# A change to a kernel

A Trainium2 kernel in raw Bass. Each change is traced through the code before it is run; then its result is given, and at the end why.

## The inputs

The reference program's inputs, by name, type and shape:

~~~text
L0_attn_hidden_states: float32 [1, 1024, 512]
L0_attn_wq: float32 [512, 512]
L0_attn_bq: float32 [512]
L0_attn_wk: float32 [512, 512]
L0_attn_bk: float32 [512]
L0_attn_wv: float32 [512, 512]
L0_attn_bv: float32 [512]
L0_attn_wl: float32 [512, 512]
L0_attn_bl: float32 [512]
L0_ffn_k0: bool [512, 512]
L0_ffn_s0: float32 []
L0_ffn_k1: bool [512, 512]
L0_ffn_s1: float32 []
L0_ffn_k2: bool [512, 512]
L0_ffn_s2: float32 []
L1_attn_Wq: float32 [512, 512]
L1_attn_Wk: float32 [512, 512]
L1_attn_Wv: float32 [512, 512]
L1_attn_Wo: float32 [512, 512]
L1_ffn_gate_w: float32 [16, 512]
L1_ffn_w_gate_up: float32 [16, 256, 512]
L1_ffn_w_down: float32 [16, 512, 128]
L1_ffn_shared_w_gate_up: float32 [1024, 512]
L1_ffn_shared_w_down: float32 [512, 512]
~~~

## The kernel

This version passes the check below. Parts that the changes do not touch are left out, as marked.

~~~python
from contextlib import ExitStack
import concourse.bass as bass
from concourse import mybir
F32 = mybir.dt.float32
F32R = mybir.dt.float32r
BF16 = mybir.dt.bfloat16
U8 = mybir.dt.uint8
U32 = mybir.dt.uint32
I32 = mybir.dt.int32
ALU = mybir.AluOpType
ACT = mybir.ActivationFunctionType
AX = mybir.AxisListType.X
P = 128
D = 512
DC = D // P
T = 1024 // P
G = 4
H = 32
HD = D // H
# ... lines 20 to 29 left out
BIG = 1e30
CH = 16
NCH = P // CH
AHEAD = 2
# ... lines 34 to 40 left out
        self.banks, self.full, self.free = banks, full, free
# ... lines 42 to 53 left out
    def take(self, engine, name):
        return self.filled(engine, name)
    def drained(self, engine, name):
        engine.wait_ge(self.free, self.number[name] + 1)
def build(nc, x, wq, wk, wv, bias, k0, k1, k2, s0, s1, s2, aq, ak, av, ao, gate, experts, shared,
          rope_c, factor_c, table_c, out, xs, ys):
    with ExitStack() as ctx:
        def sb(name, shape, dt):
            return ctx.enter_context(nc.sbuf_tensor(name, shape, dt))
        def sem(name):
            return ctx.enter_context(nc.semaphore(name))
        banks = [ctx.enter_context(nc.psum_tensor(f"bank{i}", [P, 512], F32)) for i in range(8)]
        X = sb("X", [P, T, D], F32)
        with nc.sbuf_tensor("WF", [P, 8 * DC * D], F32) as WF:
            pass
        W = sb("W", [P, 8, DC * D], F32R)
        XR = sb("XR", [P, 2 * DC * G * P], F32R)
        XT = XR[:, :].rearrange("p (a c n) -> p a c n", a=2, c=DC)
        with nc.sbuf_tensor("RPF", [P, 8192], F32) as RPF:
            pass
        RP = sb("RP", [P, 8192], F32R)
# ... lines 75 to 79 left out
        scales = sb("scales", [P, 3], F32)
# ... lines 81 to 83 left out
        mv = sb("mv", [P, T, 2], F32)
        std = sb("std", [P, T], F32)
        rstd = sb("rstd", [P, T], F32)
        offset = sb("offset", [P, T], F32)
        small = sb("small", [P, 4, CH], F32)
        hmax = sb("hmax", [P, H], F32)
        before = sb("before", [P, P], BF16)
# ... lines 91 to 96 left out
        with nc.sbuf_tensor("FP", [P, 18432], F32) as FP:
            pass
        with nc.sbuf_tensor("QS", [P, 18432], F32R) as QS:
# ... lines 100 to 111 left out
        sc = FP[:, 16384:17408].rearrange("p (b s t) -> p b s t", b=2, t=H)
# ... lines 113 to 124 stand in the diff
        rowf = FP[:, 4096:4608]
        rt = FP[:, 4608:5120]
        rh = FP[:, 17824:18336]
        parts_k = QS[:, 5120:6144].rearrange("p (a n) -> p a n", a=2)
# ... lines 129 to 132 left out
        co = FP[:, 13440:13952]
        mxT = QS[0:H, 17536:17792].rearrange("p (f q) -> p f q", q=P)
# ... lines 135 to 140 stand in the diff
                 for n in range(2)]
# ... lines 142 to 170 left out
        V = Ring(banks[0:2], sem("vbank_full"), sem("vbank_free"))
        A = Ring(banks[2:4], sem("abank_full"), sem("abank_free"))
        C = Ring(banks[4:6], sem("cbank_full"), sem("cbank_free"))
        S = Ring(banks[6:8], sem("sbank_full"), sem("sbank_free"))
        R = Ring(banks[6:8], sem("rbank_full"), sem("rbank_free"))
# ... lines 176 to 181 left out
        wc_in = [sem(f"wc_in{n}") for n in range(4)]
# ... lines 183 to 206 left out
        wo_split = sem("wo_split")
        k_ready = sem("k_ready")
        dve = sem("dve_step")
        act_step = sem("act_step")
# ... lines 211 to 215 left out
        x_ready = sem("x_ready")
        stats_ready = sem("stats_ready")
        offset_ready = sem("offset_ready")
        x_out = sem("x_out")
        std_ready = sem("std_ready")
        expd = sem("expd")
        pt_ready = sem("pt_ready")
        h_ready = sem("h_ready")
        rotated = sem("rotated")
# ... lines 225 to 231 stand in the diff
        kdiag_in = [sem(f"kdiag_in{n}") for n in range(3)]
        vdiag_in = [sem(f"vdiag_in{n}") for n in range(3)]
        ones_ready = sem("ones_ready")
# ... lines 235 to 247 left out
        def wsplit(n):
            return (W[:, 2 * n, :].rearrange("p (c n) -> p c n", c=DC), W[:, 2 * n + 1, :].rearrange("p (c n) -> p c n", c=DC))
# ... lines 250 to 266 left out
        def _(pe):
# ... lines 268 to 271 left out
            def split_terms(lhs, rhs):
                return [t for lh, ll, rh, rl in zip(*lhs, *rhs) for t in ((lh, rh), (lh, rl), (ll, rh))]
# ... lines 274 to 278 left out
            def tokens(j):
# ... lines 280 to 287 stand in the diff
                if at == 0:
                    pe.wait_ge(w_split, 1 + (0, 2, 1).index(n))
                    V.drained(pe, ("x", g * G + (G - 1 if (g, n) == (1, 2) else j)))
                    A.fill(pe, ("rows", g, n, j))
# ... lines 292 to 348 left out
            def contexts(g, *which):
                S.drained(pe, ("values", g, NCH - 1))
                for a in which:
                    b = V.fill(pe, ("context", g, a))
                    for m in range(4):
                        mm = nc.tensor.transpose(b[:, m * P:(m + 1) * P], cx[:, :, 4 * a + m], ident[:, :])
                    mm.then_inc(V.full, 1)
# ... lines 356 to 369 left out
            def last_layer(g, *which):
                pe.wait_ge(h_ready, (2 * g + 2) * DC)
                pe.wait_ge(k_ready, 1 + 2 * DC)
                ring = (V, A)[g]
                for j in which:
                    b = ring.fill(pe, ("ffn", g * G + j))
                    product(b[:, :], [(h2[g][:, a, c, j * P:(j + 1) * P], K[2][:, c, :]) for c in range(DC) for a in range(2)])\
                        .then_inc(ring.full, 1)
# ... lines 378 to 426 left out
            for c in range(NCH):
                if c + 2 < NCH:
# ... lines 429 to 434 stand in the diff
            def half(hh, rows):
                return slice(KS * hh, KS * hh + rows)
            def turn_x(t):
                pe.wait_ge(x_ready, T + t + 1)
                b = U.fill(pe, ("x2", t))
                for c in range(DC):
                    mm = nc.tensor.transpose(b[:, c * P:(c + 1) * P], X[:, t, c * P:(c + 1) * P], ident[:, :])
                mm.then_inc(U.full, 1)
            def part_of(ring, name, terms, at, count):
                b = ring.fill(pe, name) if at == 0 else ring.banks[ring.number[name] % len(ring.banks)]
                for n in range(at, at + count):
                    mm = nc.tensor.matmul(b[:, :], *terms[n], start=(n == 0), stop=(n == len(terms) - 1))
                if at + count == len(terms):
                    mm.then_inc(ring.full, 1)
            def project2(t, n, at=0, count=3 * DC):
# ... lines 450 to 456 stand in the diff
                for c in range(DC):
                    mm = nc.tensor.transpose(b[:, c * P:(c + 1) * P], rowf[:, c * P:(c + 1) * P], ident[:, :])
                mm.then_inc(U.full, 1)
# ... lines 460 to 463 left out
            def context_rows(ring, i, a):
# ... lines 465 to 468 left out
                mm.then_inc(ring.full, 1)
            def turn_context(ring, i):
                ring.drained(pe, ("context2", i, 1))
                b = ring.fill(pe, ("co", i))
                for c in range(DC):
                    mm = nc.tensor.transpose(b[:, c * P:(c + 1) * P], co[:, c * P:(c + 1) * P], ident[:, :])
                mm.then_inc(ring.full, 1)
            def output(turned, ring, i, at=0, count=3 * DC):
# ... lines 477 to 487 stand in the diff
                for m in range(2):
# ... lines 489 to 505 left out
            def weigh(i, pairs):
# ... lines 507 to 510 left out
                for u in range(2):
                    for w in range(nw):
                        for q in range(4):
                            h, hg, m = 8 * pairs + 4 * u + q, 2 * pairs + q % 2, 2 * u + q // 2
                            mm = nc.tensor.matmul(weighing[32 * q:32 * q + HD + 1, (h // 4 % 4) * P:(h // 4 % 4 + 1) * P],
                                                  vaug[:, (i - w) % 4, head(h), :], PT[hg % 4][:, w, m, :],
# ... lines 517 to 550 stand in the diff
                for s in range(8):
# ... lines 552 to 561 left out
                    if s == 2 and 2 <= t < T:
                        turn_rotated(t, 1)
                        project2(t, 2, 0, DC)
                    if s == 3 and 2 <= t < T:
                        project2(t, 2, DC, 2 * DC)
                        turn_rotated(t, 0)
# ... lines 568 to 581 stand in the diff
                    if s == 5 and r < T:
                        turn_maxima(r, 0)
                    if s == 5 and d >= 0:
                        output(U, R, d, 0, DC)
# ... lines 586 to 694 left out
        def _(sp):
# ... lines 696 to 718 left out
            sp.wait_ge(zeros_ready, 1)
            zero_slots(0, 16)
            load_kernel(1, k1)
            zero_slots(16, NB)
# ... lines 723 to 730 stand in the diff
            for c in range(NCH):
                if c == 0:
                    sp.wait_ge(diag_zero, 1)
                elif c == 2:
                    sp.wait_ge(diag_zero, 2)
                elif c >= 3:
                    C.filled(sp, ("scores", 1, c - 3))
                for j in range(G):
                    rows = slice(32 * j, 32 * j + HD)
                    sp.dma_start(kdiag[c % 3][rows, 512 * j:512 * j + 512].rearrange("p (g n) -> p g n", g=4),
                                 kT[rows].rearrange("p (g a) h -> p g (a h)", g=4)[:, :, P * c:P * c + P]).then_inc(kdiag_in[c % 3], 16)
            S.filled(sp, ("values", 1, NCH - 1))
            load_raw(1, av)
            def load_shared(e):
                if e >= 2:
                    sp.wait_ge(we_split, e - 1)
                sp.dma_start(wblock[e % 2], shared[e]).then_inc(shared_in[e % 2], 16)
# ... lines 748 to 754 stand in the diff
                    else:
                        U.drained(sp, ("turned", t, n))
                    sp.dma_start(relay[n][t % 2][blk], parts(t, n)[:, l, :].bitcast(F32)).then_inc(parts_out[n], 16)
# ... lines 758 to 765 stand in the diff
            load_shared(0)
            load_shared(1)
            sp.dma_start(gates.rearrange("p (c e) -> p c e", c=DC), gate.rearrange("(c p) e -> p c e", p=P)).then_inc(gate_in, 16)
            sp.dma_start(table, table_c).then_inc(gate_in, 16)
# ... lines 770 to 788 left out
        def _(v):
            steps = [0]
            def own(ins):
                ins.then_inc(dve, 1)
                steps[0] += 1
                v.wait_ge(dve, steps[0])
            def tt(o, a, b, op):
                return nc.vector.tensor_tensor(o, a, b, op)
# ... lines 797 to 800 left out
            def split_xt(name, parts):
                b = V.take(v, name)[:, :].rearrange("p (c n) -> p c n", c=DC)
                hi, lo = parts
                own(nc.vector.tensor_copy(hi, b))
                tt(lo, b, hi.bitcast(F32), ALU.subtract).then_inc(V.free, 1)
            highs = [0]
            def low_xt(name, parts):
# ... lines 808 to 811 left out
                tt(lo, b, hi.bitcast(F32), ALU.subtract).then_inc(V.free, 1)
# ... lines 813 to 824 stand in the diff
            def low_piece(m):
                n, q = (0, 2, 1)[m // 4], slice(m % 4 * D, m % 4 * D + D)
                v.wait_ge(w_high, 3 + m + 1)
                ins = tt(W[:, 2 * n + 1, q], raw_c[n][:, q], W[:, 2 * n, q].bitcast(F32), ALU.subtract)
                if m % 4 == 3:
                    ins.then_inc(w_split, 1)
                else:
                    ins.then_inc(dve, 1)
                    steps[0] += 1
            nc.vector.memset(epst[:, :], EPS).then_inc(small_ready, 1)
            def rows_biased(g, n, j):
# ... lines 836 to 838 left out
                if n == 2:
                    dst, turned = vrow[g][:, :, j, :], "p (h d) -> p d h"
                else:
                    dst, turned = (qrow, krow)[n][g][:, :, j, 0:HD], "p (h d) -> p h d"
# ... lines 843 to 875 left out
            def contexts_by_four(c):
# ... lines 877 to 879 left out
                tt(cx.rearrange("p (g a) d -> p a g d", g=4)[:, 4 * c:4 * c + 4], b[:, :, :, 0:HD],
                   r.broadcast_to([P, 4, 4, HD]), ALU.mult).then_inc(S.free, 1)
            def contexts(g, c):
                b = S.take(v, ("values", g, c))[:, 0:CH * HD].rearrange("p (s d) -> p s d", d=HD)
                tt(cx[:, c * CH:(c + 1) * CH, :], b,
                   small[:, 2 + c % 2, :].rearrange("p (s a) -> p s a", a=1).broadcast_to([P, CH, HD]), ALU.mult).then_inc(S.free, 1)
            def add_contexts(g, *which):
                for a in which:
# ... lines 888 to 906 stand in the diff
                    t = g * G + j
                    b = ring.take(v, ("ffn", t))
                    nc.vector.scalar_tensor_tensor(X[:, t, :], b[:, :], scales[:, 2:3], X[:, t, :], ALU.mult, ALU.add)\
# ... lines 910 to 916 stand in the diff
                        ins.then_inc(stats_ready, 1)
            def rates(tiles, batch):
                v.wait_ge(std_ready, batch + 1)
                own(nc.vector.reciprocal(rstd[:, tiles], std[:, tiles]))
                nc.vector.scalar_tensor_tensor(offset[:, tiles], mv[:, tiles, 0], -1.0, rstd[:, tiles], ALU.mult, ALU.mult)\
                    .then_inc(offset_ready, 1)
# ... lines 923 to 943 left out
            for c in range(NCH):
# ... lines 945 to 950 left out
                if c >= 1:
                    contexts(0, c - 1)
                if c == 2:
                    v.wait_ge(zeroed, 16 * ((NB + 3) // 4))
# ... lines 955 to 960 stand in the diff
                keys_out(V, 1, a)
            shift(1, 0)
            for c in range(NCH):
# ... lines 964 to 980 stand in the diff
                b = R.take(v, name)[:, :].rearrange("p (h d) -> p h d", d=HD)
# ... lines 982 to 992 left out
            def rope_sum(t, n):
                R.drained(v, ("qkv", t, n))
                if n == 0:
                    U.filled(v, ("turned", t, 1))
                elif t >= 1:
                    U.filled(v, ("turned", t - 1, 0))
                tt(rowf.rearrange("p (c x m) -> p c m x", c=4, m=4), rh.rearrange("p (c m x) -> p c m x", c=4, m=4),
                   rt.rearrange("p (c m x) -> p c m x", c=4, m=4), ALU.add).then_inc(rotated, 1)
            def parts_low(t, n):
                b = U.take(v, ("turned", t, n))
                v.wait_ge(parts_high, 2 * t + 2 - n)
                tt(parts(t, n)[:, 1, :], b[:, :], parts(t, n)[:, 0, :].bitcast(F32), ALU.subtract).then_inc(U.free, 1)
            def low_dense(name, lo, hi):
                b = U.take(v, name)[:, :].rearrange("p (c n) -> p c n", c=DC)
                highs[0] += 1
                v.wait_ge(xt_high, highs[0])
                tt(lo, b, hi.bitcast(F32), ALU.subtract).then_inc(U.free, 1)
            def context_divided(ring, i, a):
# ... lines 1011 to 1014 left out
                for m in range(2):
                    g = slice(8 * m, 8 * m + 8)
                    ins = tt(turned[:, 2 * a + m], b[:, g, 0:HD].rearrange("p (c e) d -> p c e d", e=2),
# ... lines 1018 to 1022 left out
            def add_output(ring, i):
# ... lines 1024 to 1028 left out
                ins = stats(i)
# ... lines 1030 to 1034 left out
            def row_maxima(i, s):
                n = P if i == 0 else 2 * P
                _, m0 = window(i)
                for f in (2 * s, 2 * s + 1):
                    b = V.take(v, ("rowscores", i, f))[:, :].rearrange("p (a k) -> p a k", a=2)[:, :, 0:n]
                    h = 4 * s + f % 2
                    for m in range(2):
                        ins = nc.vector.tensor_tensor_reduce(masked[:, 2 * (f % 2) + m, 0:n], b[:, m, :], maskb[:, m0:m0 + n], 1.0, -BIG,
                                                             ALU.add, ALU.max, hmax[:, h + 2 * m:h + 2 * m + 1])
                    ins.then_inc(V.free, 1)
            def maxima_split(i, f):
# ... lines 1046 to 1048 left out
                tt(mx[:, :, 1, :], m, mx[:, :, 0, :], ALU.subtract).then_inc(max_ready, 1)
            def maxima_out(i, f):
                b = U.take(v, ("mx", i, f))
# ... lines 1052 to 1099 stand in the diff
                    if r < T:
# ... lines 1101 to 1108 left out
                    if s == 2 and 2 <= t < T:
                        parts_low(t, 1)
                        rotate(t, 0)
                        rope_sum(t, 0)
# ... lines 1113 to 1138 stand in the diff
                        add_output(R, d)
# ... lines 1140 to 1146 stand in the diff
                    low_xt(("x3", t), [XT3[t // G][:, a, :, t % G * P:(t % G + 1) * P] for a in range(2)])
# ... lines 1148 to 1151 left out
            tt(gr[:, 1], gv, gr[:, 0].bitcast(F32), ALU.subtract).then_inc(gate_ready, 1)
            nc.vector.memset(picked[:, T, :], 0.0).then_inc(picked_ready, 1)
# ... lines 1154 to 1164 stand in the diff
                b = V.take(v, ("logitsT", g))
                nc.vector.tensor_copy(lgT[:, g * D:(g + 1) * D], b[0:E, :]).then_inc(V.free, 1)
# ... lines 1167 to 1170 left out
            nc.vector.tensor_copy(lg, b[:, 0:T * E].rearrange("p (t e) -> p t e", e=E)).then_inc(V.free, 1)
# ... lines 1172 to 1258 left out
            def last_stats(tiles, batch):
                for t in tiles:
                    ins = stats(t)
                    if t < tiles[-1]:
                        ins.then_inc(dve, 1)
                        steps[0] += 1
                ins.then_inc(stats_ready, 1)
                v.wait_ge(std_ready, batch + 1)
# ... lines 1267 to 1279 stand in the diff
            def act(o, i, func, **kw):
                return nc.scalar.activation(o, i, func, **kw)
            def high_part(n, slot, raw, arrived):
                s.wait_ge(arrived, 16)
                act(W[:, 2 * slot, :], raw, ACT.Copy).then_inc(w_high, 1)
            def high_piece(m):
                n, q = (0, 2, 1)[m // 4], slice(m % 4 * D, m % 4 * D + D)
                s.wait_ge(wc_in[n], 16)
                act(W[:, 2 * n, q], raw_c[n][:, q], ACT.Copy).then_inc(w_high, 1)
# ... lines 1289 to 1294 stand in the diff
            for j in range(G):
                high_xt(("x", j), XT[:, 0, :, j * P:(j + 1) * P])
# ... lines 1297 to 1299 left out
            def heads_out(ring, g, n, *which):
                dst = (qT, kT, (vT, vT1)[g])[n]
# ... lines 1302 to 1305 left out
            def exponentials(g, c):
                C.drained(s, ("scores", g, c))
                act(sc[:, c % 2], sc[:, c % 2], ACT.Exp, scale=SCALE).then_inc(expd, 1)
# ... lines 1309 to 1313 left out
            high_xt(("x", G), XT[:, 0, :, 0:G * P:G])
            high_xt(("x", G + 1), XT[:, 0, :, 1:G * P:G])
# ... lines 1316 to 1323 stand in the diff
            exponentials(0, NCH - 1)
            heads_out(A, 1, 0, *range(2, H // 4))
            heads_out(A, 1, 1, *range(0, H // 4, 2))
# ... lines 1327 to 1348 stand in the diff
                    s.wait_ge(parts_out[n], 48 * t)
                act(parts(t, n)[:, 0, :], b[:, :], ACT.Copy).then_inc(parts_high, 1)
            def values_out(t, before):
                R.drained(s, before)
                b = R.take(s, ("qkv", t, 2))
                act(vaug[:, t % 4, :, 0:HD], b[:, :].rearrange("p (h d) -> p h d", d=HD), ACT.Copy).then_inc(R.free, 1)
            def high_dense(name, hi):
                b = U.filled(s, name)[:, :].rearrange("p (c n) -> p c n", c=DC)
                act(hi, b, ACT.Copy).then_inc(xt_high, 1)
# ... lines 1358 to 1362 left out
            def weights_out(i, hg, w):
                for a in range(2):
# ... lines 1365 to 1367 left out
                    b = Q.take(s, ("keyscores", i, hg + a, w))
                    act(PT[(hg + a) % 4][:, w], b[:, :].rearrange("p (m q) -> p m q", m=4), ACT.Exp, scale=SCALE).then_inc(Q.free, 1)
# ... lines 1370 to 1406 stand in the diff
                    if step == 0 and d >= 0:
                        context_out(d, 1)
                    if i >= 0 and (step % 2 == 0 or i >= 1):
                        weights_out(i, 2 * (step // 2), step % 2)
                    if step == 2 and 2 <= t < T:
                        parts_out_high(t, 1)
                    if step == 3 and 2 <= t < T:
# ... lines 1414 to 1446 stand in the diff
            shared_high(SE - 1)
# ... lines 1448 to 1457 left out
            for k, item in enumerate(ITEMS):
# ... lines 1459 to 1468 left out
                        act(held[:, j, :], banks[4 + j][:, :], ACT.Copy).then_inc(acc_done, 1)
# ... lines 1470 to 1477 stand in the diff
        def _(p):
# ... lines 1479 to 1520 left out
            def stack_rows(t, n):
# ... lines 1522 to 1525 left out
                    p.wait_ge(minus_ready, min(t, 3) + 1)
# ... lines 1527 to 1533 stand in the diff
                    place = KS * a + 3 * HD
                    nc.gpsimd.dma_start(qS[t % 3][place:place + 2, 8 * f:8 * f + 8, :],
                                        mxT[HD * a:HD * a + HD, f, :]).then_inc(max_in[f], 16)
            def mask(i, hg, w):
                for a in range(2):
                    Q.drained(p, ("keyscores", i, hg + a, w))
                    pt = PT[(hg + a) % 4][:, w]
                    if w == 0:
                        ins = nc.gpsimd.affine_select(out=pt, in_=pt, compare_op=ALU.is_ge, fill=0.0, base=0,
                                                      pattern=[[0, 4], [1, P]], channel_multiplier=-1)
                    else:
                        ins = nc.gpsimd.affine_select(out=pt, in_=pt, compare_op=ALU.is_ge, fill=0.0, base=-1,
                                                      pattern=[[0, 4], [-1, P]], channel_multiplier=1)
                    ins.then_inc(pt_masked if w == 1 or i == 0 else pool, 1)
# ... lines 1548 to 1552 left out
            nc.gpsimd.memset(kS[:, 2].bitcast(F32), -1.0).then_inc(minus_ready, 1)
# ... lines 1554 to 1564 stand in the diff
                    if step == 2 and i >= 0:
                        stack_maxima(i, 1)
                    if step == 4 and 2 <= t < T:
# ... lines 1568 to 1637 left out
~~~

## The check

Each version is built for the chip and then run in the instruction-level simulator with its race detector on. The run must end, and the outputs must be finite and agree with the reference within bounds. A version can fail by a data race, a semaphore race, a deadlock, NaN or inf, wrong values, a read of memory that it has not written, or a refusal by the build. The simulator fills memory that was never written with NaN and refuses most reads of bytes that still belong to an earlier tile.

## Change 1, to the kernel above

~~~diff
--- before.py
+++ after.py
@@ -113,12 +113,12 @@
         pT = FP[:, 17408:18432].rearrange("p (b s t) -> p b s t", b=2, t=H)
         raw_a = [FP[:, 6144:8192], FP[:, 10240:12288], FP[:, 14336:16384]]
         x1T = [XT, QS[:, 8320:12416].rearrange("p (a c n) -> p a c n", a=2, c=DC)]
-        h1 = [RP[:, 0:4096].rearrange("p (a c n) -> p a c n", a=2, c=DC),
+        h1 = [QS[:, 0:4096].rearrange("p (a c n) -> p a c n", a=2, c=DC),
               QS[:, 12416:16512].rearrange("p (a c n) -> p a c n", a=2, c=DC)]
         h2 = x1T
         K = [W[:, 6, :].rearrange("p (c n) -> p c n", c=DC), W[:, 7, :].rearrange("p (c n) -> p c n", c=DC),
              RP[:, 4096:6144].rearrange("p (c n) -> p c n", c=DC)]
-        hf = FP[:, 16512:17536].rearrange("p (b n) -> p b n", b=2)
+        hf = [FP[:, a:a + 1024].rearrange("p (b n) -> p b n", b=2) for a in (14336, 16512)]
         raw_c = [WF[:, (2 * n + 1) * DC * D:(2 * n + 2) * DC * D] for n in range(4)]
         qS = [t.rearrange("p (a q) -> p a q", q=P) for t in (XR[:, 2048:4096], QS[:, 0:2048], QS[:, 2048:4096])]
         kS = RP[:, :].rearrange("p (s a k) -> p s a k", s=4, k=P)
@@ -135,6 +135,8 @@
         mx = FP[:, 17792:17824].rearrange("p (a l r) -> p a l r", a=2, l=2)
         masked = kraw[:, :, :].rearrange("p c n -> p (c n)").bitcast(BF16).rearrange("p (a k) -> p a k", a=4)
         XT2 = XR[:, 0:2048].rearrange("p (b a c n) -> p b a c n", b=2, a=2, c=DC)
+        x2T = [QS[:, 0:1024].rearrange("p (a c n) -> p a c n", a=2, c=DC)] + [XT2[:, 0]] * (T - 1)
+        coT = XT2[:, 1]
         relay_in = [[ys[a:a + 3 * P, :].bitcast(F32R).rearrange("(d m) n -> d (m n)", m=4) for a in (6 * P * n, 6 * P * n + 3 * P)]
                     for n in range(2)]
         relay = [[ys[a:a + 3 * P, :].rearrange("(x b m) n -> b x m n", b=3, m=4) for a in (6 * P * n, 6 * P * n + 3 * P)]
@@ -225,7 +227,7 @@
         turned_halves = sem("turned_halves")
         parts_high = sem("parts_high")
         parts_out = [sem("qparts_out"), sem("kparts_out")]
-        stack_in = [sem("qstack_in"), sem("kstack_in")]
+        stack_in = [[sem(f"qstack_in{b}") for b in range(2)], [sem(f"kstack_in{b}") for b in range(2)]]
         max_in = [sem(f"max_in{f}") for f in range(2)]
         minus_ready = sem("minus_ready")
         diag_zero = sem("diag_zero")
@@ -280,8 +282,8 @@
                 return [[XT[:, a, c, j * P:(j + 1) * P] for c in range(DC)] for a in range(2)]
             def every_fourth(j):
                 return [[XT[:, a, c, j:G * P:G] for c in range(DC)] for a in range(2)]
-            def tokens2(b):
-                return [[XT2[:, b, a, c, :] for c in range(DC)] for a in range(2)]
+            def turned_parts(t):
+                return [[t[:, a, c, :] for c in range(DC)] for a in range(2)]
             def chunks(w):
                 return [[m[:, c, :] for c in range(DC)] for m in w]
             def project(g, n, j, at=0, count=3 * DC):
@@ -429,6 +431,8 @@
                     scores_by_four(c + 2)
                 if AHEAD <= c < AHEAD + G:
                     turn_x1(c - AHEAD)
+                elif c >= AHEAD + G:
+                    hidden(0, 0, *range(2 * (c - AHEAD - G), 2 * (c - AHEAD - G) + 2))
                 values_by_four(c)
             def head(z):
                 return 8 * (z // 2 % 4) + 2 * (z // 8) + z % 2
@@ -450,7 +454,7 @@
                 if at == 0:
                     U.drained(pe, ("x2", t))
                     pe.wait_ge(w_split, 4 + (1, 0, 2).index(n))
-                part_of(R, ("qkv", t, n), split_terms(tokens2(0), chunks(wsplit((1, 2, 0).index(n)))), at, count)
+                part_of(R, ("qkv", t, n), split_terms(turned_parts(x2T[t]), chunks(wsplit((1, 2, 0).index(n)))), at, count)
             def turn_rotated(t, n):
                 pe.wait_ge(rotated, 2 * t + 2 - n)
                 b = U.fill(pe, ("turned", t, n))
@@ -477,11 +481,11 @@
                 if at == 0:
                     turned.drained(pe, ("co", i))
                     pe.wait_ge(wo_split, 1)
-                part_of(ring, ("wo", i), split_terms(tokens2(1), chunks(wsplit(3))), at, count)
+                part_of(ring, ("wo", i), split_terms(turned_parts(coT), chunks(wsplit(3))), at, count)
             def row_scores(i, s):
                 if s == 0:
-                    pe.wait_ge(stack_in[1], 32 * (i + 1))
-                    pe.wait_ge(stack_in[0], 32 * (i + 1))
+                    pe.wait_ge(stack_in[1][i % 2], 32 * (i // 2 + 1))
+                    pe.wait_ge(stack_in[0][i % 2], 32 * (i // 2 + 1))
                 slots, _ = window(i)
                 n = P if i == 0 else 2 * P
                 both = [V.fill(pe, ("rowscores", i, 2 * s + a))[:, :].rearrange("p (a k) -> p a k", a=2)[:, :, 0:n] for a in range(2)]
@@ -517,34 +521,33 @@
                                                   start=(w == 0), stop=(w == nw - 1))
                 mm.then_inc(weighed, 2)
             pe.wait_ge(masks_ready, 6)
-            hidden(0, 0, 0)
             contexts(1, 0, 1)
-            hidden(0, 0, 1)
-            contexts(1, 2)
-            hidden(0, 0, 2)
-            contexts(1, 3)
-            hidden(0, 0, 3)
-            hidden(0, 1, *range(DC))
+            hidden(0, 1, 0)
+            contexts(1, 2, 3)
+            hidden(0, 1, 1, 2, 3)
+            last_layer(0, 0, 1, 2)
+            turn_x(0)
+            last_layer(0, 3)
+            project2(0, 1)
             turn_x1(G)
             turn_x1(G + 1)
-            last_layer(0, 0, 1)
+            project2(0, 0)
             turn_x1(G + 2)
             turn_x1(G + 3)
-            last_layer(0, 2, 3)
-            hidden(1, 0, 0, 1, 2)
-            turn_x(0)
+            turn_rotated(0, 1)
+            hidden(1, 0, 0, 1)
+            turn_rotated(0, 0)
+            hidden(1, 0, 2)
+            turn_x(1)
             hidden(1, 0, 3)
-            project2(0, 1)
-            project2(0, 0)
+            project2(0, 2)
+            project2(1, 1)
             hidden(1, 1, 0)
-            turn_rotated(0, 1)
-            hidden(1, 1, 1)
-            turn_rotated(0, 0)
-            project2(0, 2)
-            hidden(1, 1, 2, 3)
-            turn_x(1)
-            last_layer(1, 0)
-            project2(1, 1)
+            project2(1, 0)
+            turn_rotated(1, 1)
+            hidden(1, 1, 1, 2)
+            turn_rotated(1, 0)
+            hidden(1, 1, 3)
             pe.wait_ge(ones_ready, 1)
             for i in range(-1, T):
                 t, r, d = i + 2, i + 1, i - 1
@@ -568,14 +571,10 @@
                     if s == 4 and d >= 0:
                         turn_context(U, d)
                     if (i, s) == (-1, 0):
-                        project2(1, 0)
-                        turn_rotated(1, 1)
+                        project2(1, 2)
+                    if i == -1 and s in (1, 3, 4, 5):
+                        last_layer(1, (1, 3, 4, 5).index(s))
                     if (i, s) == (-1, 2):
-                        project2(1, 2)
-                        turn_rotated(1, 0)
-                    if i == -1 and s in (1, 3, 4):
-                        last_layer(1, (1, 3, 4).index(s) + 1)
-                    if (i, s) == (-1, 3):
                         turn_x(2)
                     if (i, s) == (-1, 7):
                         A.drained(pe, ("ffn", T - 1))
@@ -723,8 +722,9 @@
             load_kernel(2, k2)
             def load_raw(n, w):
                 sp.dma_start(raw_c[n].rearrange("p (c n) -> p c n", c=DC), w.rearrange("(c p) n -> p c n", p=P)).then_inc(wc_in[n], 16)
-            A.drained(sp, ("rows", 1, 1, G - 1))
+            A.drained(sp, ("rows", 1, 0, G - 1))
             load_raw(0, ak)
+            A.drained(sp, ("rows", 1, 2, G - 1))
             load_raw(2, aq)
             A.drained(sp, ("heads", 1, 1, H // 4 - 2))
             V.drained(sp, ("heads", 1, 1, H // 4 - 1))
@@ -748,7 +748,7 @@
             def relay_rows(t, n):
                 m = 2 * t + 1 - n
                 if t >= 2:
-                    sp.wait_ge(stack_in[n], 32 * (t - 1))
+                    sp.wait_ge(stack_in[n][t % 2], 32 * (t // 2))
                 for blk, l in ((0, 0), (1 + n, 0), (2 - n, 1)):
                     if l == 0:
                         sp.wait_ge(parts_high, m + 1)
@@ -758,8 +758,9 @@
             for t in range(T):
                 relay_rows(t, 1)
                 relay_rows(t, 0)
-                if t == 0:
+                if t == 1:
                     A.filled(sp, ("hidden", 1, 1, DC - 1))
+                    sp.wait_ge(stack_in[0][1], 32)
                     load_raw(3, ao)
             sp.wait_ge(rotated, 2 * T)
             sp.wait_ge(parts_out[0], 48 * T)
@@ -813,12 +814,6 @@
             def stats(t):
                 own(nc.vector.bn_stats(st6[:, t, :], X[:, t, :]))
                 return nc.vector.bn_aggr(mv[:, t, :], st6[:, t, :])
-            def normalise(tiles, batch):
-                v.wait_ge(std_ready, batch + 1)
-                own(nc.vector.reciprocal(rstd[:, tiles], std[:, tiles]))
-                for t in range(tiles.start, tiles.stop):
-                    nc.vector.tensor_scalar(X[:, t, :], X[:, t, :], mv[:, t, 0:1], rstd[:, t:t + 1],
-                                            ALU.subtract, ALU.mult).then_inc(x_ready, 1)
             def low_part(n, slot, raw):
                 v.wait_ge(w_high, n + 1)
                 tt(W[:, 2 * slot + 1, :], raw, W[:, 2 * slot, :].bitcast(F32), ALU.subtract).then_inc(w_split, 1)
@@ -888,19 +883,20 @@
                     b = V.take(v, ("context", g, a))[:, :].rearrange("p (m j h) -> p j h m", m=4, j=G)
                     xv = X[:, g * G:(g + 1) * G, :].rearrange("p j (h d) -> p j h d", d=HD)[:, :, :, 4 * a:4 * a + 4]
                     tt(xv, xv, b, ALU.add).then_inc(V.free, 1)
-            def first_stats(g):
+            def first_stats(g, *which):
                 V.drained(v, ("context", g, HD // 4 - 1))
-                for j in range(G):
+                for j in which:
                     ins = stats(g * G + j)
                     if j < G - 1:
                         ins.then_inc(dve, 1)
                         steps[0] += 1
-                ins.then_inc(stats_ready, 1)
+                    else:
+                        ins.then_inc(stats_ready, 1)
             def hidden_low(g, layer, *which):
                 dst = (h1, h2)[layer][g]
                 for o in which:
                     A.drained(v, ("hidden", g, layer, o))
-                    tt(dst[:, 1, o, :], hf[:, o % 2, :], dst[:, 0, o, :].bitcast(F32), ALU.subtract).then_inc(h_ready, 1)
+                    tt(dst[:, 1, o, :], hf[g][:, o % 2, :], dst[:, 0, o, :].bitcast(F32), ALU.subtract).then_inc(h_ready, 1)
             def ffn_out(g, *which):
                 ring = (V, A)[g]
                 for j in which:
@@ -910,7 +906,7 @@
                         .then_inc(ring.free, 1)
                     ring.drained(v, ("ffn", t))
                     ins = stats(t)
-                    if j < G - 1:
+                    if j < G - 1 and t > 0:
                         ins.then_inc(dve, 1)
                         steps[0] += 1
                     else:
@@ -955,6 +951,9 @@
                 if c + 2 < NCH:
                     rows_biased(1, (0, 2, 1)[c // 2], 2 * (c % 2))
                     rows_biased(1, (0, 2, 1)[c // 2], 2 * (c % 2) + 1)
+                if c in (3, 5):
+                    for m in range(2 * c - 6, 2 * c - 2):
+                        low_piece(m)
             contexts(0, NCH - 1)
             add_contexts(0, *range(HD // 4))
             for a in range(1, H // 4, 2):
@@ -964,17 +963,15 @@
                 if c + 1 < NCH:
                     shift(1, c + 1)
                 if c == 0:
-                    first_stats(0)
+                    first_stats(0, *range(G))
                 turn_weights(c)
                 if c >= 1:
                     contexts_by_four(c - 1)
                 if c == 0:
-                    normalise(slice(0, G), 0)
+                    rates(slice(0, G), 0)
                 if AHEAD <= c < AHEAD + G:
                     low_xt(("x1", c - AHEAD), tile_parts(c - AHEAD))
-                if 2 <= c < 6:
-                    low_piece(2 * c - 4)
-                    low_piece(2 * c - 3)
+            hidden_low(0, 0, 0, 1)
             contexts_by_four(NCH - 1)
             def rotate(t, n):
                 name = ("qkv", t, n)
@@ -1052,48 +1049,57 @@
                 if i >= 1:
                     v.wait_ge(max_in[f], 32 * i)
                 nc.vector.tensor_copy(mxT[:, f, :], b[0:H, 0:P]).then_inc(U.free, 1)
+            def normalise(tiles, batch):
+                v.wait_ge(std_ready, batch + 1)
+                own(nc.vector.reciprocal(rstd[:, tiles], std[:, tiles]))
+                for t in range(tiles.start, tiles.stop):
+                    nc.vector.tensor_scalar(X[:, t, :], X[:, t, :], mv[:, t, 0:1], rstd[:, t:t + 1],
+                                            ALU.subtract, ALU.mult).then_inc(x_ready, 1)
             def shared_low(e):
                 v.wait_ge(we_high, e + 1)
                 tt(W[:, 2 * e + 1, 0:WCOLS], wblock[e % 2], W[:, 2 * e, 0:WCOLS].bitcast(F32), ALU.subtract).then_inc(we_split, 1)
-            xa, ca = ([XT2[:, b, a] for a in range(2)] for b in range(2))
+            xa = [[x2T[t][:, a] for a in range(2)] for t in range(T)]
+            ca = [coT[:, a] for a in range(2)]
             def low_x1(*tiles):
                 for t in tiles:
                     low_xt(("x1", t), [x1T[1][:, a, :, t % G * P:(t % G + 1) * P] for a in range(2)])
-            add_contexts(1, 0)
-            hidden_low(0, 0, 0)
-            add_contexts(1, 1)
-            hidden_low(0, 0, 1)
-            add_contexts(1, 2)
-            hidden_low(0, 0, 2)
-            add_contexts(1, 3)
-            hidden_low(0, 0, 3)
-            first_stats(1)
+            hidden_low(0, 0, 2, 3)
+            add_contexts(1, 0, 1)
             conn_weights(2)
-            hidden_low(0, 1, 0, 1)
+            add_contexts(1, 2, 3)
+            for o in range(DC):
+                hidden_low(0, 1, o)
+                first_stats(1, o)
             rates(slice(G, T), 1)
-            hidden_low(0, 1, 2, 3)
+            ffn_out(0, 0)
+            rates(slice(0, 1), 2)
+            ffn_out(0, 1)
+            low_dense(("x2", 0), xa[0][1], xa[0][0])
+            ffn_out(0, 2, 3)
+            rates(slice(1, G), 3)
             low_x1(G, G + 1)
-            ffn_out(0, 0, 1)
+            rotate(0, 1)
+            rope_sum(0, 1)
             low_x1(G + 2, G + 3)
-            ffn_out(0, 2, 3)
-            rates(slice(0, G), 2)
-            hidden_low(1, 0, 0, 1, 2)
-            low_dense(("x2", 0), xa[1], xa[0])
-            hidden_low(1, 0, 3)
+            parts_low(0, 1)
+            rotate(0, 0)
+            rope_sum(0, 0)
+            hidden_low(1, 0, 0)
+            parts_low(0, 0)
+            hidden_low(1, 0, 1)
             for m in range(8, 12):
                 low_piece(m)
-            rotate(0, 1)
-            rope_sum(0, 1)
-            rotate(0, 0)
-            hidden_low(1, 1, 0)
-            parts_low(0, 1)
-            rope_sum(0, 0)
-            hidden_low(1, 1, 1)
-            parts_low(0, 0)
-            hidden_low(1, 1, 2, 3)
-            low_dense(("x2", 1), xa[1], xa[0])
+            low_dense(("x2", 1), xa[1][1], xa[1][0])
+            hidden_low(1, 0, 2, 3)
             rotate(1, 1)
             rope_sum(1, 1)
+            hidden_low(1, 1, 0)
+            parts_low(1, 1)
+            rotate(1, 0)
+            rope_sum(1, 0)
+            hidden_low(1, 1, 1, 2)
+            parts_low(1, 0)
+            hidden_low(1, 1, 3)
             for i in range(-1, T):
                 t, r, d = i + 2, i + 1, i - 1
                 for s in range(8):
@@ -1113,26 +1119,19 @@
                     if s == 3 and r < T:
                         maxima_split(r, 0)
                     if (i, s) == (-1, 3):
-                        low_dense(("x2", 2), xa[1], xa[0])
+                        low_dense(("x2", 2), xa[2][1], xa[2][0])
                     if s == 3 and 2 <= t < T:
                         parts_low(t, 0)
                     if s == 4 and d >= 0:
                         low_dense(("co", d), ca[1], ca[0])
-                    if i == -1 and s in (0, 2, 4, 5):
-                        ffn_out(1, (0, 2, 4, 5).index(s))
-                    if (i, s) == (-1, 0):
-                        parts_low(1, 1)
-                    if (i, s) == (-1, 1):
-                        rotate(1, 0)
-                        rope_sum(1, 0)
-                    if (i, s) == (-1, 2):
-                        parts_low(1, 0)
+                    if i == -1 and s in (2, 4, 5, 6):
+                        ffn_out(1, (2, 4, 5, 6).index(s))
                     if s == 5 and r < T:
                         maxima_out(r, 0)
                     if (i, s) == (-1, 6):
-                        rates(slice(G, T), 3)
+                        rates(slice(G, T), 4)
                     if s == 6 and 2 <= t < T - 1:
-                        low_dense(("x2", t + 1), xa[1], xa[0])
+                        low_dense(("x2", t + 1), xa[t + 1][1], xa[t + 1][0])
                     if s == 7 and r < T:
                         maxima_split(r, 1)
                     if s == 7 and d >= 0:
@@ -1140,7 +1139,7 @@
                 if i == T - 2:
                     shared_low(0)
                     shared_low(1)
-            normalise(slice(0, T - 1), 4)
+            normalise(slice(0, T - 1), 5)
             shared_low(2)
             def low_x3(*tiles):
                 for t in tiles:
@@ -1154,11 +1153,11 @@
             context_divided(V, T - 1, 0)
             context_divided(V, T - 1, 1)
             low_x3(0, 1)
-            split_xt(("co", T - 1), [XT2[:, 1, a] for a in range(2)])
+            split_xt(("co", T - 1), ca)
             low_x3(2, 3)
             add_output(V, T - 1)
             low_x3(4, 5, 6)
-            normalise(slice(T - 1, T), 5)
+            normalise(slice(T - 1, T), 6)
             for g in range(2):
                 if g == 1:
                     low_x3(T - 1)
@@ -1267,13 +1266,13 @@
                 q = slice(tiles[0], tiles[-1] + 1)
                 own(nc.vector.reciprocal(rstd[:, q], std[:, q]))
                 nc.vector.scalar_tensor_tensor(offset[:, q], mv[:, q, 0], -1.0, rstd[:, q], ALU.mult, ALU.mult).then_inc(offset_ready, 1)
-            last_stats(range(0, G), 6)
+            last_stats(range(0, G), 7)
             for a in range(G, T, 2):
                 for t in (a, a + 1):
                     v.wait_ge(routed_added, t - G + 1)
                     collect([t], [banks[4 + t - G]])
                 v.wait_ge(x_summed, a + 2)
-                last_stats(range(a, a + 2), 7 + (a - G) // 2)
+                last_stats(range(a, a + 2), 8 + (a - G) // 2)
         @block.scalar
         def _(s):
             steps = [0]
@@ -1289,6 +1288,8 @@
             def roots(tiles, batch):
                 s.wait_ge(stats_ready, batch + 1)
                 act(std[:, tiles], mv[:, tiles, 1], ACT.Sqrt, bias=epst[:, 0:1]).then_inc(std_ready, 1)
+            def normalise(t):
+                act(X[:, t, :], X[:, t, :], ACT.Identity, scale=rstd[:, t:t + 1], bias=offset[:, t:t + 1]).then_inc(x_ready, 1)
             def high_xt(name, hi):
                 b = V.filled(s, name)[:, :].rearrange("p (c n) -> p c n", c=DC)
                 act(hi, b, ACT.Copy).then_inc(xt_high, 1)
@@ -1316,8 +1317,20 @@
             exponentials(0, 0)
             high_xt(("x", G + 2), XT[:, 0, :, 2:G * P:G])
             high_xt(("x", G + 3), XT[:, 0, :, 3:G * P:G])
+            def hidden_out(g, layer, *which):
+                dst = (h1, h2)[layer][g]
+                for o in which:
+                    n = (2 * g + layer) * DC + o
+                    b = A.take(s, ("hidden", g, layer, o))
+                    if n >= 2:
+                        s.wait_ge(h_ready, n - 1)
+                    act(dst[:, 0, o, :], b[:, :], ACT.Relu, scale=scales[:, layer:layer + 1]).then_inc(act_step, 1)
+                    act(hf[g][:, o % 2, :], b[:, :], ACT.Relu, scale=scales[:, layer:layer + 1]).then_inc(A.free, 1)
             for c in range(1, NCH - 1):
                 exponentials(0, c)
+                if 3 <= c:
+                    high_piece(2 * c - 6)
+                    high_piece(2 * c - 5)
             A.drained(s, ("rows", 1, 1, G - 1))
             C.filled(s, ("scores", 0, NCH - 1))
             heads_out(A, 1, 0, 0, 1)
@@ -1327,22 +1340,15 @@
             heads_out(A, 1, 2, *range(HD // 4))
             exponentials(1, 0)
             roots(slice(0, G), 0)
-            for c in range(1, NCH):
+            exponentials(1, 1)
+            s.wait_ge(offset_ready, 1)
+            for t in range(G):
+                normalise(t)
+            for c in range(2, NCH):
                 exponentials(1, c)
                 if AHEAD <= c < AHEAD + G:
                     high_xt(("x1", c - AHEAD), XT[:, 0, :, (c - AHEAD) * P:(c - AHEAD + 1) * P])
-                if 2 <= c < 6:
-                    high_piece(2 * c - 4)
-                    high_piece(2 * c - 3)
-            def hidden_out(g, layer, *which):
-                dst = (h1, h2)[layer][g]
-                for o in which:
-                    n = (2 * g + layer) * DC + o
-                    b = A.take(s, ("hidden", g, layer, o))
-                    if n >= 2:
-                        s.wait_ge(h_ready, n - 1)
-                    act(dst[:, 0, o, :], b[:, :], ACT.Relu, scale=scales[:, layer:layer + 1]).then_inc(act_step, 1)
-                    act(hf[:, o % 2, :], b[:, :], ACT.Relu, scale=scales[:, layer:layer + 1]).then_inc(A.free, 1)
+            hidden_out(0, 0, *range(DC))
             def parts_out_high(t, n):
                 b = U.filled(s, ("turned", t, n))
                 if t >= 1:
@@ -1370,37 +1376,42 @@
             def shared_high(e):
                 s.wait_ge(shared_in[e % 2], 16 * (e // 2 + 1))
                 act(W[:, 2 * e, 0:WCOLS], wblock[e % 2], ACT.Copy).then_inc(we_high, 1)
-            def normalise(t):
-                act(X[:, t, :], X[:, t, :], ACT.Identity, scale=rstd[:, t:t + 1], bias=offset[:, t:t + 1]).then_inc(x_ready, 1)
-            hidden_out(0, 0, *range(DC))
-            hidden_out(0, 1, 0, 1)
+            hidden_out(0, 1, *range(DC))
+            high_piece(8)
+            high_piece(9)
             roots(slice(G, T), 1)
-            hidden_out(0, 1, 2, 3)
-            s.wait_ge(offset_ready, 1)
-            normalise(G)
+            s.wait_ge(offset_ready, 2)
             for t in range(G, T):
-                if t + 1 < T:
-                    normalise(t + 1)
+                normalise(t)
+            roots(slice(0, 1), 2)
+            s.wait_ge(offset_ready, 3)
+            normalise(0)
+            high_dense(("x2", 0), x2T[0][:, 0])
+            roots(slice(1, G), 3)
+            for t in (G, G + 1):
                 high_xt(("x1", t), x1T[1][:, 0, :, t % G * P:(t % G + 1) * P])
-            hidden_out(1, 0, 0, 1)
-            roots(slice(0, G), 2)
-            s.wait_ge(offset_ready, 2)
-            normalise(0)
+            s.wait_ge(offset_ready, 4)
+            normalise(1)
+            for t in (G + 2, G + 3):
+                high_xt(("x1", t), x1T[1][:, 0, :, t % G * P:(t % G + 1) * P])
+            parts_out_high(0, 1)
+            hidden_out(1, 0, 0)
+            high_piece(10)
+            high_piece(11)
+            hidden_out(1, 0, 1)
+            parts_out_high(0, 0)
             hidden_out(1, 0, 2)
-            high_dense(("x2", 0), XT2[:, 0, 0])
+            high_dense(("x2", 1), x2T[1][:, 0])
             hidden_out(1, 0, 3)
-            for m in range(8, 12):
-                high_piece(m)
-            for t in range(1, G):
+            s.wait_ge(ones_ready, 1)
+            values_out(0, ("qkv", 0, 0))
+            for t in (2, 3):
                 normalise(t)
             hidden_out(1, 1, 0)
-            parts_out_high(0, 1)
-            hidden_out(1, 1, 1)
-            parts_out_high(0, 0)
-            s.wait_ge(ones_ready, 1)
-            values_out(0, ("qkv", 0, 0))
-            hidden_out(1, 1, 2, 3)
-            high_dense(("x2", 1), XT2[:, 0, 0])
+            parts_out_high(1, 1)
+            hidden_out(1, 1, 1, 2)
+            parts_out_high(1, 0)
+            hidden_out(1, 1, 3)
             for i in range(-1, T):
                 t, d = i + 2, i - 1
                 for step in range(8):
@@ -1414,33 +1425,31 @@
                         values_out(t, ("qkv", t, 0))
                         parts_out_high(t, 0)
                     if step == 4 and d >= 0:
-                        high_dense(("co", d), XT2[:, 1, 0])
+                        high_dense(("co", d), coT[:, 0])
                     if (i, step) == (-1, 0):
-                        parts_out_high(1, 1)
-                    if (i, step) == (-1, 2):
                         values_out(1, ("qkv", 1, 0))
-                        parts_out_high(1, 0)
                     if (i, step) == (-1, 3):
-                        high_dense(("x2", 2), XT2[:, 0, 0])
-                        high_part(15, 3, raw_c[3], wc_in[3])
-                    if (i, step) == (-1, 5):
-                        roots(slice(G, T), 3)
-                        s.wait_ge(offset_ready, 3)
+                        high_dense(("x2", 2), x2T[2][:, 0])
+                    if (i, step) == (-1, 6):
+                        roots(slice(G, T), 4)
+                        s.wait_ge(offset_ready, 5)
                         for t4 in range(G, T):
                             normalise(t4)
+                    if (i, step) == (0, 6):
+                        high_part(15, 3, raw_c[3], wc_in[3])
                     if step == 6 and i >= 0:
                         context_out(i, 0)
                     if step == 6 and 2 <= t < T - 1:
-                        high_dense(("x2", t + 1), XT2[:, 0, 0])
+                        high_dense(("x2", t + 1), x2T[t + 1][:, 0])
                     if i == T - 2 and step in (2, 5):
                         shared_high(step // 3)
                     if i == T - 1 and step == 2:
                         shared_high(2)
             context_out(T - 1, 1)
-            roots(slice(0, T - 1), 4)
+            roots(slice(0, T - 1), 5)
             for t in range(G):
                 high_xt(("x3", t), XT3[0][:, 0, :, t * P:(t + 1) * P])
-            roots(slice(T - 1, T), 5)
+            roots(slice(T - 1, T), 6)
             for t in range(G, T):
                 high_xt(("x3", t), XT3[1][:, 0, :, t % G * P:(t % G + 1) * P])
             V.drained(s, ("wo", T - 1))
@@ -1470,8 +1479,8 @@
                 if k >= 1 and k != LAST + 1 and ITEMS[k - 1][0] == "block":
                     block_out(k - 1)
             for n, (a, b) in enumerate(((0, G), (G, G + 2), (G + 2, T))):
-                roots(slice(a, b), 6 + n)
-                s.wait_ge(offset_ready, n + 4)
+                roots(slice(a, b), 7 + n)
+                s.wait_ge(offset_ready, n + 6)
                 for t in range(a, b):
                     act(X[:, t, :], X[:, t, :], ACT.Identity, scale=rstd[:, t:t + 1], bias=offset[:, t:t + 1]).then_inc(x_out, 1)
         @block.gpsimd
@@ -1527,7 +1536,7 @@
                 rows = relay_in[n][t % 2]
                 for a in range(2):
                     dst = (qS[t % 3], kS[:, t % 4])[n][KS * a:KS * a + 3 * HD]
-                    nc.gpsimd.dma_start(dst.rearrange("d a q -> d (a q)"), rows[3 * HD * a:3 * HD * a + 3 * HD]).then_inc(stack_in[n], 16)
+                    nc.gpsimd.dma_start(dst.rearrange("d a q -> d (a q)"), rows[3 * HD * a:3 * HD * a + 3 * HD]).then_inc(stack_in[n][t % 2], 16)
             def stack_maxima(t, f):
                 U.drained(p, ("mx", t, f))
                 for a in range(2):
@@ -1554,11 +1563,10 @@
             for i in range(-1, T):
                 t, r = i + 2, i + 1
                 for step in range(8):
-                    if (i, step) == (0, 1):
+                    if (i, step) == (1, 0):
                         p.wait_ge(w_high, 16)
                         nc.gpsimd.tensor_tensor(W[:, 7, :], raw_c[3], W[:, 6, :].bitcast(F32), ALU.subtract).then_inc(wo_split, 1)
                     if (i, step) == (0, 3):
-                        p.wait_ge(wo_split, 1)
                         nc.gpsimd.memset(kS[:, 3].bitcast(F32), -1.0).then_inc(minus_ready, 1)
                     if i >= 0 and (step % 2 == 0 or i >= 1):
                         mask(i, 2 * (step // 2), step % 2)
~~~

### Trace

1. Hunks in order.
- `h1[0]` moves from `RP[:, 0:4096]` to `QS[:, 0:4096]`; `hf` becomes two buffers, at FP 14336 and 16512.
- `x2T` puts tile 0 at `QS[:, 0:1024]` and the rest at `XT2[:, 0]`; `coT` is `XT2[:, 1]`.
- `stack_in` is split by parity for PE, SP and Pool.
- PE: `hidden(0, 0, ...)` moves into c = 6, 7; the tail is reordered over rings V, A, U, R.
- SP: `load_raw(0)` and `load_raw(2)` come earlier, `load_raw(3)` later with a new wait.
- DVE: low pieces move, `first_stats` is split, `rates` replaces the first `normalise`, batches are renumbered, the tail is reordered.
- ACT: `normalise` for tiles 0 to 3, pieces moved, tail reordered.
- Pool: `wo_split` work moves to (1, 0); one wait is dropped.

2. Do the statistics counts agree? `stats_ready` gets 1 from group 0, 2 from `first_stats(1, 3)`, 3 from tile 0 (`t > 0` is false), 4 from tile 3, 5 from tile 7. The `roots` batches 0 to 4 wait for 1 to 5. The five `rates` calls bring `offset_ready` to 5, which ACT awaits as 1, 2, 3, 4, 5; the end waits for `n + 6`. `x_ready` reaches 4, then 8, then 9 with `normalise(0)`, and `turn_x(0)` waits for `T + 0 + 1` = 9. These agree.

3. Weight pieces. With NCH = 128 // 16 = 8, ACT does pieces 0,1 at c = 3 up to 6,7 at c = 6; DVE does 0..3 at c = 3 and 4..7 at c = 5. Can DVE at c = 3 wait for a piece behind a blocked exponential? ACT issues piece 2 after `exponentials(0, 4)`. The shift that feeds it is in omitted lines; the g = 1 loop does `shift(1, c + 1)` ahead of its other work. Nothing printed shows a cycle. `load_raw(0)` follows `A.drained(sp, ("rows", 1, 0, G - 1))`, so W slot 0 has had its last printed row product. `w_split` becomes 4, 5, 6 for n = 0, 2, 1, matching `4 + (1, 0, 2).index(n)`.

4. Early hidden layer. At c = 7 PE fills hidden 2 and 3, needing ACT to free 0 and 1. ACT reaches `hidden_out(0, 0, ...)` after `exponentials(1, 7)`, whose scores were requested at c = 5. For n = 0, 1 there is no `h_ready` wait. For n = 2 it waits for 1, which DVE gives after its c loop. No cycle.

5. V ring: PE fills contexts 0..3, ffn 0..3, x1 4..7. DVE frees contexts 0,1,2,3, ffn 0,1,2,3, then `low_x1(G, G + 1)` and `low_x1(G + 2, G + 3)`. Same order, one engine. A ring: ACT frees hidden in order 0..3 per layer, then DVE frees ffn 4..7. The `xt_high` order is x2 0, x1 4, 5, 6, 7, x2 1, x2 2 on both engines.

6. Storage. `x2T[0]` lies over `h1[0]`. ACT writes it after `turn_x(0)`, which needs the normalised ffn output of tile 0, hence all of `hidden(0, 1)`. That closes. `x2T[1]` lies over `h2[0]` in XR; PE issues `turn_x(1)` after `last_layer(0, 3)`, and matmuls complete in order. `h1[1]` starts at 12416, so its high part ends at 14464 and overlaps `hf[0]` at 14336. ACT writes it only after x1 of group 1 has been split by DVE, behind `hidden_low(0, 1, 3)`. Closed. Earlier tenants of QS 0:4096 are in omitted lines.

7. Parity semaphores: tile 2 waits for `32 * (2 // 2)` = 32 on parity 0, tile 0's two DMAs; PE at i = 7 waits for 32 * 4 on parity 1. This fits the Trainium skill's DMA page, which asks for one semaphore per in-flight slot. `w_high` reaches 3 + 12 + 1 = 16 for Pool. `high_part(15, ...)` at (0, 6) precedes Pool's (1, 0).

8. R ring, two banks (6, 7). PE fills, counted from 0: qkv(0,1) #0, (0,0) #1, (0,2) #2, (1,1) #3, (1,0) #4. DVE's `rotate` takes #0, #1, #3, #4; ACT's `values_out(0, ("qkv", 0, 0))` frees #2. A fill of #4 must wait for three frees, meaning #0, #1, #2, because #4 reuses #2's bank. Can DVE's free of #3 stand in for ACT's free of #2?

9. Conditions for #3. `project2(1, 1)` needs `U.drained(pe, ("x2", 1))`, `w_split` 4 and two R frees. None concerns #2. The x2 1 drain needs ACT's `high_dense(("x2", 1), x2T[1][:, 0])`. Before the change `values_out(0, ...)` stood before that `high_dense` on ACT, so the x2 1 chain put free #2 before #3 could even be filled. Now ACT runs:
`high_dense(("x2", 1), x2T[1][:, 0])`, `hidden_out(1, 0, 3)`, `s.wait_ge(ones_ready, 1)`, `values_out(0, ("qkv", 0, 0))`.

10. Does DVE supply another order? It runs `low_dense(("x2", 1), ...)`, `hidden_low(1, 0, 2, 3)`, `rotate(1, 1)`. The `hidden_low` wait is met by `hidden_out(1, 0, 3)`, still ahead of `values_out(0)`. `rotate` begins `b = R.take(v, name)`, which is only `self.filled`. `rope_sum(1, 1)` holds `R.drained(v, ("qkv", 1, 1))`, but that is called after `rotate`. The middle lines of `rotate` are left out, and with them the exact line of its free. `values_out` waits for `before` = (0,0), so it orders itself behind #1, not #3 behind it.

11. Does PE supply it? Between `project2(1, 1)` and `project2(1, 0)` stands only `hidden(1, 1, 0)`, which needs `h_ready` from `hidden_low(1, 0, 3)`, again before `values_out(0)`. So PE's wait for the third R free can be met by ACT's #2 or by DVE's #3. If DVE came first, PE would overwrite the bank that ACT still reads.

12. Is it the same elsewhere? For t = 1, `values_out(1)` is at (-1, 0) and `high_dense(("x2", 2), ...)` at (-1, 3): ordered. For t ≥ 2, `values_out(t)` is at step 3 and x2 t+1 at step 6: ordered. Only tile 0 lost its chain, because the separate `x2T[0]` let x2 1 be written while tile 0's value product was pending.

13. Remaining deadlock check of the tail: `hidden_out(1, 0, 2)` (n = 10) waits for 9, given by `hidden_low(1, 0, 0)`; n = 14 waits for 13, given by `hidden_low(1, 1, 0)`. SP's wait on `stack_in[0][1]` depends on tile 1 rows, issued by SP before it. No cycle shows.

14. Weighing: the counts, the storage overlaps and the printed tail orders close. What stands out is the R free semaphore, where increments by ACT for qkv(0,2) and DVE for qkv(1,1) are unordered and PE's fill for qkv(1,0) waits on their count. On likely timing ACT comes first, so values would be right, but a detector that follows orders should report the semaphore. An unseen wait in `rotate` is what could rescue it. The forecast is a semaphore race.

Verdict before the run: it fails with a semaphore race (chance of passing: 27 in 100).

### Result

The version passed the check. It also gave the right result on a Trainium2 chip.

## Why change 1 passed

A near version failed with a semaphore race:

~~~text
SemaphoreRace: Pool (I-9431) increments semaphore 193:kstack_in from 32 to 48 and is not ordered after PE (I-2433)'s wait for it >= 32, which can be met by Pool (I-9424) (incremented it to 16), Pool (I-9425) (incremented it to 32) and also by Pool (I-9425) (incremented it to 32) and this update: on hardware the wait may pass after either.
~~~

From that version to this one:

~~~diff
--- before.py
+++ after.py
@@ -228,5 +228,5 @@
         parts_high = sem("parts_high")
         parts_out = [sem("qparts_out"), sem("kparts_out")]
-        stack_in = [sem("qstack_in"), sem("kstack_in")]
+        stack_in = [[sem(f"qstack_in{b}") for b in range(2)], [sem(f"kstack_in{b}") for b in range(2)]]
         max_in = [sem(f"max_in{f}") for f in range(2)]
         minus_ready = sem("minus_ready")
@@ -485,6 +485,6 @@
             def row_scores(i, s):
                 if s == 0:
-                    pe.wait_ge(stack_in[1], 32 * (i + 1))
-                    pe.wait_ge(stack_in[0], 32 * (i + 1))
+                    pe.wait_ge(stack_in[1][i % 2], 32 * (i // 2 + 1))
+                    pe.wait_ge(stack_in[0][i % 2], 32 * (i // 2 + 1))
                 slots, _ = window(i)
                 n = P if i == 0 else 2 * P
@@ -749,5 +749,5 @@
                 m = 2 * t + 1 - n
                 if t >= 2:
-                    sp.wait_ge(stack_in[n], 32 * (t - 1))
+                    sp.wait_ge(stack_in[n][t % 2], 32 * (t // 2))
                 for blk, l in ((0, 0), (1 + n, 0), (2 - n, 1)):
                     if l == 0:
@@ -761,5 +761,5 @@
                 if t == 1:
                     A.filled(sp, ("hidden", 1, 1, DC - 1))
-                    sp.wait_ge(stack_in[0], 64)
+                    sp.wait_ge(stack_in[0][1], 32)
                     load_raw(3, ao)
             sp.wait_ge(rotated, 2 * T)
@@ -1537,5 +1537,5 @@
                 for a in range(2):
                     dst = (qS[t % 3], kS[:, t % 4])[n][KS * a:KS * a + 3 * HD]
-                    nc.gpsimd.dma_start(dst.rearrange("d a q -> d (a q)"), rows[3 * HD * a:3 * HD * a + 3 * HD]).then_inc(stack_in[n], 16)
+                    nc.gpsimd.dma_start(dst.rearrange("d a q -> d (a q)"), rows[3 * HD * a:3 * HD * a + 3 * HD]).then_inc(stack_in[n][t % 2], 16)
             def stack_maxima(t, f):
                 U.drained(p, ("mx", t, f))
~~~

The place that the near version's message names is `kstack_in`. The change moves `turn_rotated(1, 1)` from `(i, s) == (-1, 0)` to before PE's loop, so tile 1's rows can be stacked while PE has not yet passed its wait for tile 0.

With one semaphore per stack, PE waits `32 * (i + 1)` = 32 for tile 0. The near version's message names that wait: I-9424 and I-9425 raise the count to 16 and 32, and I-9431 raises it to 48 with no order after PE (I-2433)'s wait. I-9431 is likely tile 1's first stacking DMA. The rule, from the message, is that an increment able to meet an earlier wait must be ordered after it or after the increments that the wait counted. The Trainium skill's DMA page gives the hardware reason: engine completions of a later DMA can fill an earlier DMA's count.

`stack_in[n][t % 2]` sends tile 1 to another semaphore. On parity 0 the next increments are tile 2's. They need `turn_rotated(2, ...)`, issued by PE at i = 0, while the first half of tile 0's maxima is already turned at i = -1 (`turn_maxima(r, 0)`). PE's wait therefore comes first.

In the passing kernel before the change, the in-loop place of `turn_rotated(1, 1)` likely gave that order.

The trace in hindsight. Steps 8 to 10 read the printed lines rightly; step 11 went wrong when it concluded from them that the third `R` free is open to DVE's `("qkv", 1, 1)` before ACT's `("qkv", 0, 2)`, and step 14 called the two frees unordered and made that the forecast. The run reported no such race. The interior of `rotate`, where a wait could stand, was treated as giving no order, although step 10 itself said those lines are not printed and step 14 named a wait there as a possible rescue; that is no ground for a verdict. The printed `R.drained(s, before)` in `values_out` shows frees on this ring being ordered across engines on purpose, so a like wait in `rotate` is likely; which line orders it is not shown.

Step 7 reached the right place but checked only values (32, and 128 at i = 7) and cited the per-slot advice. It did not ask whether tile 2's increments follow PE's wait for tile 0. The printed `if s == 2 and 2 <= t < T` with `turn_rotated(t, 1)`, at i = 0, answers that.

Step 6 named only `h1[1]`'s high part; the low part, from 14464, also overlaps `hf[0]`.

To carry over. When a change lets a later tile's DMAs start before an earlier tile's wait, check that the later increments go to another semaphore or are ordered after that wait or after the increments that it counts, and on a split semaphore repeat the check for the next tile of the same parity.
